# A change to a kernel

A Trainium2 kernel in raw Bass. Each change is traced through the code before it is run; then its result is given, and at the end why.

## The inputs

From the reference program:

~~~python
kernel_name = 'mk_prb_d1_jaxref_r8_0dc7c0'
_drawn_inputs = setup_inputs
def setup_inputs(seed: int=0):
    np.random.seed(seed)
    _w = jnp.asarray
    def _L0_attn_setup():
        import jax, jax.numpy as jnp
        import numpy as np
        HEADS = 16
        DIM_HEAD = 64
        RMS_EPS = 1e-12
        key = jax.random.key(seed)
        k1, k2, k3 = jax.random.split(key, 3)
        b, n, dim = (2, 256, 128)
        dim_inner = HEADS * DIM_HEAD
        x = jax.random.normal(k1, (b, n, dim), dtype=jnp.float32)
        gamma = jnp.ones((dim,), dtype=jnp.float32)
        w_qkv = jax.random.normal(k2, (dim, 3 * dim_inner), dtype=jnp.float32) * dim ** (-0.5)
        w_out = jax.random.normal(k3, (dim_inner, dim), dtype=jnp.float32) * dim_inner ** (-0.5)
        return {'x': x, 'gamma': gamma, 'w_qkv': w_qkv, 'w_out': w_out}
    _L0_attn_in = _L0_attn_setup()
    def _L0_ffn_setup():
        import jax, jax.numpy as jnp
        import numpy as np
        B, S, D, F, E = (2, 256, 128, 512, 8)
        LN_EPS = 1e-05
        def _layer_norm(x, gamma, beta):
            mu = jnp.mean(x, axis=-1, keepdims=True)
            var = jnp.mean(jnp.square(x - mu), axis=-1, keepdims=True)
            return (x - mu) * jax.lax.rsqrt(var + LN_EPS) * gamma + beta
        key = jax.random.key(seed)
        ks = jax.random.split(key, 8)
        def xavier(k, shape):
            fan_in, fan_out = (shape[-1], shape[-2])
            a = jnp.sqrt(6.0 / (fan_in + fan_out))
            return jax.random.uniform(k, shape, jnp.float32, -a, a)
        return {'tgt': jax.random.normal(ks[0], (B, S, D), jnp.float32), 'Wr': xavier(ks[1], (E, D)), 'br': jnp.zeros((E,), jnp.float32), 'W1': xavier(ks[2], (E, F, D)), 'b1': jnp.zeros((E, F), jnp.float32), 'W2': xavier(ks[3], (E, D, F)), 'b2': jnp.zeros((E, D), jnp.float32), 'gamma': jnp.ones((D,), jnp.float32), 'beta': jnp.zeros((D,), jnp.float32)}
    _L0_ffn_in = _L0_ffn_setup()
    _d = {'L0_attn_x': _L0_attn_in['x'], 'L0_attn_gamma': _L0_attn_in['gamma'], 'L0_attn_w_qkv': _L0_attn_in['w_qkv'], 'L0_attn_w_out': _L0_attn_in['w_out'], 'L0_ffn_Wr': _L0_ffn_in['Wr'], 'L0_ffn_br': _L0_ffn_in['br'], 'L0_ffn_W1': _L0_ffn_in['W1'], 'L0_ffn_b1': _L0_ffn_in['b1'], 'L0_ffn_W2': _L0_ffn_in['W2'], 'L0_ffn_b2': _L0_ffn_in['b2'], 'L0_ffn_gamma': _L0_ffn_in['gamma'], 'L0_ffn_beta': _L0_ffn_in['beta']}
    _x0 = _d['L0_attn_x']
    _d['L0_attn_x'] = jax.random.normal(jax.random.fold_in(jax.random.key(seed), 1), (4, 1024, 128), dtype=_x0.dtype)
    del _x0
    return _d
def setup_inputs(seed=0):
    import zlib
    import numpy as np
    out = dict(_drawn_inputs(seed))
    spreads = {'L0_attn_gamma': (1.0, 0.2),
     'L0_ffn_br': (0.0, 0.1),
     'L0_ffn_b1': (0.0, 0.1),
     'L0_ffn_b2': (0.0, 0.1),
     'L0_ffn_gamma': (1.0, 0.2),
     'L0_ffn_beta': (0.0, 0.1)}
    factors = {}
    for name, (base, spread) in spreads.items():
        noise = np.random.default_rng([zlib.crc32(name.encode()), seed]).standard_normal(out[name].shape)
        drawn = base * np.exp(spread * noise) if base else spread * noise
        out[name] = jnp.asarray(drawn.astype(out[name].dtype))
    for name, factor in factors.items():
        out[name] = (out[name] * factor).astype(out[name].dtype)
    return out
~~~

## The kernel

This version passes the check below. Parts that the changes do not touch are left out, as marked.

~~~python
from contextlib import ExitStack
import concourse.bass as bass
from concourse import mybir
ALU = mybir.AluOpType
ACT = mybir.ActivationFunctionType
AX_X = mybir.AxisListType.X
AX_XY = mybir.AxisListType.XY
F32 = mybir.dt.float32
F32R = mybir.dt.float32r
BF16 = mybir.dt.bfloat16
I32 = mybir.dt.int32
U32 = mybir.dt.uint32
P = 128
BANK = 512
LN_EPS = 1e-5
RMS_EPS = 1e-12
TINY = 1e-30
MASKED = -1e30
def attention_and_experts(nc, x, attn_gamma, w_qkv, w_out, w_router, b_router,
                          w1, b1, w2, b2, ffn_gamma, ffn_beta, out):
    BATCH, SEQ, D = x.shape
    EXPERTS, FF, _ = w1.shape
    HEAD = 64
    HEADS = w_out.shape[0] // HEAD
    PAIRS = HEADS // 2
    TILES = SEQ // P
    ALL_TILES = BATCH * TILES
    GROUP = BANK // P
    FT = FF // P
    SCALE = float(HEAD) ** -0.5
# ... lines 31 to 33 left out
    with ExitStack() as whole:
        def sb(ctx, name, shape, dt=F32):
            return ctx.enter_context(nc.sbuf_tensor(name, shape, dt))
        def ps(ctx, name, shape, dt=F32):
            return ctx.enter_context(nc.psum_tensor(name, shape, dt))
        def sem(name):
            return whole.enter_context(nc.semaphore(name))
        acc = sb(whole, "acc", [P, ALL_TILES, D])
# ... lines 42 to 51 left out
        REGIONS = 2
        RT = ALL_TILES // REGIONS
        REGION = 2 * RT + EXPERTS - 1
        SORTED = REGIONS * REGION
        sorted_x = nc.dram_tensor("sorted_x", [SORTED * P, D], F32).ap()
        sorted_y = nc.dram_tensor("sorted_y", [SORTED * P, D], F32).ap()
# ... lines 58 to 89 left out
        RSQRT_STEPS = 11
# ... lines 91 to 104 left out
        with ExitStack() as ph1:
            LOAD = 3
            RESULTS = 3
# ... lines 108 to 125 left out
            before = sb(ph1, "before", [P, EXPERTS, EXPERTS])
# ... lines 127 to 153 left out
            slot = sb(ph1, "slot", [P, RT, EXPERTS])
# ... lines 155 to 193 left out
            def freed(u):
                return u // 4 + 1
            UNROLL = 2 * LOAD
            FIRST = 3
            LOOPS = (SORTED - FIRST - 1) // UNROLL
# ... lines 199 to 620 left out
        wout_loaded = sem("wout_loaded")
        wqk_hi_done = sem("wqk_hi_done")
        wqk_split = sem("wqk_split")
        mask_zeroed = sem("mask_zeroed")
        attn_consts = sem("attn_consts")
# ... lines 626 to 632 left out
        p_split = sem("p_split")
# ... lines 634 to 636 left out
        scores_ready = sem("scores_ready")
        probs_ready = sem("probs_ready")
        pv_done = sem("pv_done")
        heads_out = [sem(f"heads_out{i}") for i in range(2)]
        recip_done = sem("recip_done")
        y_added = sem("y_added")
        stored = sem("stored")
        small2_loaded = sem("small2_loaded")
# ... lines 645 to 648 left out
        with ExitStack() as ph2:
# ... lines 650 to 653 left out
            v_hi = [sb(ph2, f"v_hi{i}", [P, TILES, 2, HEAD + 1], F32R) for i in range(2)]
            v_lo = [sb(ph2, f"v_lo{i}", [P, TILES, 2, HEAD], F32R) for i in range(2)]
            RING = 6
            probs = sb(ph2, "probs", [P, RING, BANK])
            p_hi = sb(ph2, "p_hi", [P, RING, BANK], F32R)
            p_lo = sb(ph2, "p_lo", [P, RING, BANK], F32R)
            heads = sb(ph2, "heads", [HEAD + 1, 2, SEQ])
            wqk_hi = sb(ph2, "wqk_hi", [P, 2, P], F32R)
            wqk_lo = sb(ph2, "wqk_lo", [P, 2, P], F32R)
            wo = sb(ph2, "wo", [HEAD + 1, 2, D + 1])
            ident16 = sb(ph2, "ident16", [P, P], BF16)
            later = sb(ph2, "later", [P, P], BF16)
            row_max = sb(ph2, "row_max", [P, 2, TILES])
            shift = sb(ph2, "shift", [GROUP, 2, P], F32R)
            rden = sb(ph2, "rden", [P, 2, 4])
            fgamma = sb(ph2, "fgamma", [P, D])
            fbeta = sb(ph2, "fbeta", [P, D])
            places = sb(ph2, "places", [P, 2 * GROUP], U32)
# ... lines 672 to 679 left out
            head_ps = ps(ph2, "head_ps", [P, SEQ])
# ... lines 681 to 683 left out
            LAST = [3, 11]
            CH = len(chunks)
            DIAG = [q0 == j * P for _, j, q0 in chunks]
            WIDTH = [(half + 1) * BANK - q0 for half, _, q0 in chunks]
            LAG = 4
            CONSTS = 7
            G = BATCH * 2
            max_parts = [(0, 0), (1, 1), (2, 0), (3, 1), (7, None), (6, None), (5, None), (4, None)]
            MAX_AT = [0, 1, 2, 3, 4, 6, 8, 10]
            PARTS = len(max_parts)
            BEFORE = [-1, -1, 0, 1, 3, 4, 5, 6]
            HALF_MAX = [3, PARTS - 1]
            assert CH % 2 == 0
            PROJECT_AT = [{0: 0, 1: 1, 3: 2, 5: 3}, {1: 4, 5: 5}]
            GATHER_AT = [(1, c) for c in (6, 7, 8, 9, 10, 11)] + [(2, c) for c in (1, 3, 5)]
            COMBINE_AT = [(g, c) for g in (3, 4, 5) for c in (0, 2, 3, 6, 7, 10, 11)][:10 + RSQRT_STEPS]
            COMBINE_STEPS = 11 + RSQRT_STEPS
            Y_AT = [6, 9, 10]
            y_units = [(0, 3), (3, 3), (6, 2)]
            CUT = 11
            MISC_KINDS = ("project", "shift", "y")
            TAKEN_LATER = {"project_lo": "project", "add": "y"}
            def beside(g, c, last):
                order, at = [], g * CH + c
                final = G if last else 2 * G
                if g < final:
                    order.append(("score", g, c))
                if g + 1 < final and c in MAX_AT:
                    order.append(("max", g + 1, MAX_AT.index(c)))
                if c in PROJECT_AT[g % 2] and (g // 2 + 1) * 2 < final:
                    order.append(("project", g // 2 + 1, PROJECT_AT[g % 2][c]))
                    order.append(("project_lo", *order[-1][1:]))
                if g and g < final and c in Y_AT:
                    order.append(("y", g - 1, Y_AT.index(c)))
                    order.append(("add", g - 1, Y_AT.index(c)))
                if g + 1 < final and c == 7:
                    order.append(("shift", g + 1, 0))
                if g < final and c == 1:
                    order.append(("shift", g, 1))
                if (g, c) in GATHER_AT:
                    order.append(("gather", GATHER_AT.index((g, c)), 0))
                if (g, c) in COMBINE_AT:
                    order.append(("combine", COMBINE_AT.index((g, c)), 0))
                if g == G - 3 and c == 10 and not last:
                    order.append(("weights", 0, 0))
                if at >= LAG:
                    order.append(("pv", (at - LAG) // CH, (at - LAG) % CH))
                return order
            def numbered(order, n):
                out_, place = [], {}
                for o in order:
                    if o[0] in MISC_KINDS:
                        place[o] = n
                        out_.append((*o, n))
                        n += 1
                    elif o[0] in TAKEN_LATER:
                        out_.append((*o, place[(TAKEN_LATER[o[0]], *o[1:])]))
                    else:
                        out_.append((*o, None))
                return out_
            def misc_units(order):
                return [o[:3] for o in order if o[0] in MISC_KINDS]
            before_loop = ([(kind, 0, n) for n in range(6) for kind in ("project", "project_lo")]
                           + [("max", 0, m) for m in range(PARTS)]
                           + [("shift", 0, 0)])
            for c in range(CUT):
                before_loop += beside(0, c, False)
            before_loop = numbered(before_loop, 0)
            first_units = misc_units(before_loop)
            MISC0 = len(first_units)
            def plan(last):
                order = []
                for at in range(CUT, G * CH + (LAG if last else CUT)):
                    order += beside(at // CH, at % CH, last)
                if last:
                    order += [(kind, G - 1, n) for n in range(len(y_units)) for kind in ("y", "add")]
                return numbered(order, MISC0)
            MISC = len(misc_units(plan(False)))
            assert MISC % 2 == 0
            def n_max(hp, g, m):
                return hp * (G * PARTS) + (g * PARTS + m)
            def n_chunk(hp, g, c):
                return hp * (G * CH) + (g * CH + c)
            def n_misc(hp, u):
                return hp * MISC + u
            def n_half(hp, g, half):
                return hp * (G * 2) + (g * 2 + half)
            def n_y(hp, g, n):
                return hp * (G * len(y_units)) + (g * len(y_units) + n)
            def n_batch(hp, p):
                return hp * BATCH + p
            def run(walk, eng):
                walk(0, before_loop, False)
                with eng.Fori(0, PAIRS - 1) as hp:
                    walk(hp, plan(False), False)
                walk(PAIRS - 1, plan(True), True)
            with nc.Block() as block:
                @block.sync
                def _(sp):
                    def out_weights(hp):
                        src = w_out.rearrange("(h s c) d -> c h s d", s=2, c=HEAD)
                        sp.dma_start(wo[0:HEAD, :, 0:D], src[:, bass.ds(hp, 1)].rearrange("c h s d -> c (h s) d")
                                     ).then_inc(wout_loaded, 16)
                    def copies(hp, p):
                        i = p % 2
                        sp.wait_ge(hi_done, n_batch(hp, p) * 8 + 8)
                        for s in range(2):
                            k_hi, q_hi = k_a[i][s][0:HEAD, :].bitcast(F32), q_a[i][s][0:HEAD, :].bitcast(F32)
                            sp.dma_start(k_a[i][s][HEAD:P, :].bitcast(F32), k_hi).then_inc(copies_done, 16)
                            sp.dma_start(q_b[i][s][0:HEAD, :].bitcast(F32), q_hi).then_inc(copies_done, 16)
                    sp.dma_start(fgamma[:], ffn_gamma.partition_broadcast(P)).then_inc(small2_loaded, 16)
                    sp.dma_start(fbeta[:], ffn_beta.partition_broadcast(P)).then_inc(small2_loaded, 16)
                    sp.wait_ge(attn_consts, 1)
                    out_weights(0)
                    def lay_shift(hp, g, half):
                        sp.wait_ge(shift_turned, n_half(hp, g, half) + 1)
                        row = q_b[g // 2 % 2][g % 2][HEAD:HEAD + 1, half * BANK:(half + 1) * BANK]
                        sp.dma_start(row.bitcast(F32).rearrange("o (t p) -> o t p", p=P),
                                     shift[:, half].bitcast(F32)).then_inc(shift_done[half], 16)
                    def walk(hp, order, last):
                        for o in order:
                            if o[0] == "shift":
                                lay_shift(hp, o[1], o[2])
                            if o[0] == "project" and o[2] == 3:
                                copies(hp, o[1])
                            if o[0] == "gather" and o[1] == 0:
                                sp.wait_ge(group_taken, hp + 1)
                                sp.dma_start(x_row[:], x_tiles[:, bass.ds(hp * GROUP, GROUP)]).then_inc(x_again, 16)
                            if o[0] == "project" and o[1] == BATCH - 1 and o[2] == 5 and not last:
                                sp.wait_ge(misc_ready, n_misc(hp, o[3]) + 1)
                                qkv_weights(sp, hp + 1)
                            if o[0] == "y" and o[1:3] == (G - 1, len(y_units) - 1) and not last:
                                sp.wait_ge(misc_ready, n_misc(hp, o[3]) + 1)
                                out_weights(hp + 1)
                        if last:
                            sp.wait_ge(comb_step, PAIRS * COMBINE_STEPS)
                            for p in range(BATCH):
                                sp.wait_ge(y_added, n_y(hp, 2 * p + 1, len(y_units) - 1) + 3)
                                sp.dma_start(out_tiles[:, p * TILES:(p + 1) * TILES],
                                             acc[:, p * TILES:(p + 1) * TILES]).then_inc(stored, 16)
                            sp.wait_ge(stored, 16 * BATCH)
                    run(walk, sp)
                @block.gpsimd
                def _(pool):
                    pool.memset(wo[:], 0.0).then_inc(mask_zeroed, 1)
                    for i in range(2):
                        pool.memset(v_hi[i][:, :, :, HEAD:HEAD + 1].bitcast(F32), 1.0).then_inc(mask_zeroed, 1)
                    pool.memset(later[:], 0.0).then_inc(mask_zeroed, 1)
                    pool.wait_ge(mask_zeroed, 4)
                    pool.memset(wo[HEAD:HEAD + 1, :, D:D + 1], 1.0).then_inc(attn_consts, 1)
                    n = 1
                    for i in range(2):
                        for s in range(2):
                            pool.wait_ge(attn_consts, n)
                            pool.memset(k_b[i][s][HEAD:HEAD + 1, :].bitcast(F32), 1.0).then_inc(attn_consts, 1)
                            n += 1
                    pool.wait_ge(attn_consts, n)
                    pool.tensor_copy(ident16[:], ident[:]).then_inc(attn_consts, 1)
                    pool.affine_select(out=later[:], in_=later[:], pattern=[[1, P]], compare_op=ALU.is_ge,
                                       fill=MASKED, base=0, channel_multiplier=-1).then_inc(attn_consts, 1)
                    pool.wait_ge(attn_consts, CONSTS)
                    def walk(hp, order, last):
                        for o in order:
                            if o[0] == "gather" and o[1]:
                                n = o[1] - 1
                                pool.wait_ge(group_taken, hp + 1)
                                pool.sem_inc(waited, 1)
                                pool.indirect_dma_start(
                                    two_y[:, n], None, sorted_y,
                                    bass.IndirectOffsetOnAxis(ap=places[:, n:n + 1], axis=0)).then_inc(gathered, 16)
                            if o[0] != "score":
                                continue
                            _, g, c, _ = o
                            slot = (g * CH + c) % RING
                            pool.wait_ge(probs_ready, n_chunk(hp, g, c) + 1 + 2)
                            w = WIDTH[c]
                            pool.tensor_tensor(p_lo[:, slot, 0:w], probs[:, slot, 0:w],
                                               p_hi[:, slot, 0:w].bitcast(F32),
                                               ALU.subtract).then_inc(p_split, 1)
                    run(walk, pool)
                @block.scalar
                def _(act):
                    act.sem_inc(probs_ready, 2)
                    act.sem_inc(heads_out[0], 1)
                    act.sem_inc(heads_out[1], 1)
                    def w_hi(hp):
                        act.wait_ge(qkv_loaded, hp * 16 + 16)
                        act.activation(wqk_hi[:], w_raw[:, 0:2], ACT.Copy).then_inc(wqk_hi_done, 1)
                    def project(hp, p, n, u):
                        i = p % 2
                        act.wait_ge(misc_ready, n_misc(hp, u) + 1)
                        src = misc_ps[u % 2]
                        if n < 4:
                            dst, cols = (q_a, k_a)[n // 2][i], slice(n % 2 * BANK, (n % 2 + 1) * BANK)
                            for s in range(2):
                                act.activation(dst[s][0:HEAD, cols], src[s * HEAD:(s + 1) * HEAD, :],
                                               ACT.Copy).then_inc(hi_done, 1)
                        else:
                            t = (n - 4) * GROUP
                            act.activation(v_hi[i][:, t:t + GROUP, :, 0:HEAD],
                                           src[:].rearrange("p (t s c) -> p t s c", s=2, c=HEAD),
                                           ACT.Copy).then_inc(v_hi_done, 1)
# ... lines 886 to 890 left out
                    def walk(hp, order, last):
                        for o in order:
                            kind, g, c, u = o
                            if kind == "score":
                                half, j, q0 = chunks[c]
                                width = (half + 1) * BANK - q0
                                act.wait_ge(scores_ready, n_chunk(hp, g, c) + 1)
                                act.wait_ge(pv_done, n_chunk(hp, g, c) + 1)
                                for p in (probs, p_hi):
                                    ins = act.activation(p[:, (g * CH + c) % RING, 0:width],
                                                         score_ps[(g * CH + c) % 2][:, 0:width], ACT.Exp,
                                                         scale=SCALE)
                                ins.then_inc(probs_ready, 1)
                            elif kind == "project":
                                project(hp, g, c, u)
                            elif kind == "weights":
                                w_hi(hp + 1)
                            elif kind == "shift":
                                shifts(hp, g, c, u)
                            elif kind == "pv" and c in LAST:
                                half = LAST.index(c)
                                cols = slice(half * BANK, (half + 1) * BANK)
                                act.wait_ge(pv_done, n_chunk(hp, g, c) + 1 + RING)
                                act.activation(heads[:, g % 2, cols], head_ps[0:HEAD + 1, cols],
                                               ACT.Copy).then_inc(heads_out[half], 1)
                    run(walk, act)
                @block.vector
                def _(dve):
                    def w_lo(hp):
                        dve.wait_ge(wqk_hi_done, hp + 1)
                        dve.tensor_tensor(wqk_lo[:], w_raw[:, 0:2], wqk_hi[:].bitcast(F32),
                                          ALU.subtract).then_inc(wqk_split, 1)
                    def project(hp, p, n, u):
                        i = p % 2
                        if n >= 4:
                            t = (n - 4) * GROUP
                            dve.wait_ge(v_hi_done, n_batch(hp, p) * 2 + (n - 3))
                            dve.tensor_tensor(v_lo[i][:, t:t + GROUP],
                                              misc_ps[u % 2][:].rearrange("p (t s c) -> p t s c", s=2, c=HEAD),
                                              v_hi[i][:, t:t + GROUP, :, 0:HEAD].bitcast(F32),
                                              ALU.subtract).then_inc(v_done, 1)
                            return
                        cols = slice(n % 2 * BANK, (n % 2 + 1) * BANK)
                        src = misc_ps[u % 2]
                        for s in range(2):
                            dve.wait_ge(hi_done, n_batch(hp, p) * 8 + (n * 2 + s + 1))
                            hi = (q_a, k_a)[n // 2][i][s][0:HEAD, cols].bitcast(F32)
                            lo = q_a[i][s][HEAD:P, cols] if n < 2 else k_b[i][s][0:HEAD, cols]
                            ins = dve.tensor_tensor(lo, src[s * HEAD:(s + 1) * HEAD, :], hi, ALU.subtract)
                        ins.then_inc(lo_done, 1)
# ... lines 941 to 948 left out
                    def combine(hp, part):
# ... lines 950 to 987 left out
                        else:
                            dve.tensor_tensor(x_row[:], x_row[:], fbeta[:].unsqueeze(1).broadcast_to(over),
                                              ALU.add).then_inc(comb_step, 1)
                            dve.wait_ge(comb_step, hp * COMBINE_STEPS + (part + 1))
                            ins = dve.tensor_tensor(acc[:, toks], acc[:, toks], x_row[:], ALU.add)
                        ins.then_inc(comb_step, 1)
                    def denominators(hp, g, n, u):
                        t0, tiles = y_units[n]
                        src = misc_ps[u % 2][:, 0:tiles * (D + 1)].rearrange("p (t d) -> p t d", t=tiles)
                        dve.wait_ge(misc_ready, n_misc(hp, u) + 1)
                        dve.reciprocal(rden[:, u % 2, 0:tiles], src[:, :, D]).then_inc(recip_done, 1)
                    def add_y(hp, g, n, u):
                        t0, tiles = y_units[n]
                        src = misc_ps[u % 2][:, 0:tiles * (D + 1)].rearrange("p (t d) -> p t d", t=tiles)
                        dve.wait_ge(recip_done, n_y(hp, g, n) + 1)
                        for t in range(tiles):
                            row = acc[:, g // 2 * TILES + t0 + t]
                            ins = dve.scalar_tensor_tensor(out=row, in0=src[:, t, 0:D], scalar=rden[:, u % 2, t:t + 1],
                                                           in1=row, op0=ALU.mult, op1=ALU.add)
                        ins.then_inc(y_added, 1)
                    dve.sem_inc(pv_done, RING)
                    dve.sem_inc(y_added, 2)
                    w_lo(0)
                    def walk(hp, order, last):
                        for o in order:
                            kind, g, c, u = o
                            if kind == "max":
                                maximum(hp, g, c)
                            elif kind == "project_lo":
                                project(hp, g, c, u)
                            elif kind == "weights":
                                w_lo(hp + 1)
                            elif kind == "y":
                                denominators(hp, g, c, u)
                            elif kind == "add":
                                add_y(hp, g, c, u)
                            elif kind == "gather" and g == 0:
                                dve.tensor_copy(places[:].rearrange("p (n q) -> p n q", n=2),
                                                slots[:, :, bass.ds(hp * GROUP, GROUP)]).then_inc(group_taken, 1)
                            elif kind == "combine":
                                combine(hp, g)
                    run(walk, dve)
                @block.tensor
                def _(pe):
                    def misc_read(hp, kind, g, n):
                        if kind == "project" and n < 4:
                            pe.wait_ge(lo_done, n_batch(hp, g) * 4 + (n + 1))
                        elif kind == "project":
                            pe.wait_ge(v_done, n_batch(hp, g) * 2 + (n - 3))
                        elif kind == "shift":
                            pe.wait_ge(shift_turned, n_half(hp, g, n) + 1)
                        else:
                            pe.wait_ge(y_added, n_y(hp, g, n) + 3)
                    def misc_bank(hp, u):
                        if u >= 2:
                            misc_read(hp, *units[u - 2])
                        if 0 <= u - MISC0 < 2:
                            kind, g, n = misc_units(plan(False))[u - MISC0 - 2]
                            misc_read(hp, kind, g - (BATCH if kind == "project" else G), n)
                        return misc_ps[u % 2]
                    def project(hp, p, n, u):
                        toks = (p % BATCH) * SEQ
                        dst = misc_bank(hp, u)
                        if n < 4:
                            w = n // 2
                            cols = slice(toks + n % 2 * BANK, toks + (n % 2 + 1) * BANK)
                            if n == 0:
                                pe.wait_ge(wqk_split, hp + (p // BATCH + 1))
                            pe.matmul(dst[:], wqk_hi[:, w], nT_hi[:, cols], start=True, stop=False)
                            pe.matmul(dst[:], wqk_hi[:, w], nT_lo[:, cols], start=False, stop=False)
                            ins = pe.matmul(dst[:], wqk_lo[:, w], nT_hi[:, cols], start=False, stop=True)
                        else:
                            for q in range(GROUP):
                                t0 = toks + ((n - 4) * GROUP + q) * P
                                ins = pe.matmul(dst[:, q * P:(q + 1) * P], nT[:, t0:t0 + P], w_raw[:, 2],
                                                start=True, stop=True)
                        ins.then_inc(misc_ready, 1)
# ... lines 1065 to 1091 left out
                    def score(hp, g, c):
# ... lines 1093 to 1097 left out
                        if g == 0 and c == 0:
                            pe.wait_ge(attn_consts, CONSTS)
                        if j == 0:
                            pe.wait_ge(shift_done[half], hp * (16 * G) + (16 * g + 16))
                        pe.matmul(dst, k_a[i][s][:, keys], q_a[i][s][:, qs], start=True, stop=False)
                        ins = pe.matmul(dst, k_b[i][s][:, keys], q_b[i][s][:, qs], start=False, stop=not DIAG[c])
                        if DIAG[c]:
                            ins = pe.matmul(dst[:, 0:P], ident16[:], later[:], start=False, stop=True)
                        ins.then_inc(scores_ready, 1)
                    def values(hp, g, c):
                        half, j, q0 = chunks[c]
                        i, s = g // 2 % 2, g % 2
                        width = (half + 1) * BANK - q0
                        pe.wait_ge(p_split, n_chunk(hp, g, c) + 1)
                        if j == 0:
                            pe.wait_ge(heads_out[half], hp * G + (g + 1))
                        if c == 0:
                            pe.wait_ge(v_done, n_batch(hp, g // 2) * 2 + 2)
                        slot, cols = (g * CH + c) % RING, slice(q0, (half + 1) * BANK)
                        pe.matmul(head_ps[0:HEAD + 1, cols], v_hi[i][:, j, s], p_hi[:, slot, 0:width],
                                  start=(j == 0), stop=False)
                        pe.matmul(head_ps[0:HEAD, cols], v_lo[i][:, j, s], p_hi[:, slot, 0:width],
                                  start=False, stop=False)
                        pe.matmul(head_ps[0:HEAD + 1, cols], v_hi[i][:, j, s], p_lo[:, slot, 0:width],
                                  start=False, stop=c in LAST).then_inc(pv_done, 1)
                    def project_out(hp, g, n, u):
                        t0, tiles = y_units[n]
                        dst = misc_bank(hp, u)
                        if n == 0:
                            pe.wait_ge(heads_out[0], hp * G + (g + 2))
                            pe.wait_ge(heads_out[1], hp * G + (g + 2))
                            if g == 0:
                                pe.wait_ge(wout_loaded, hp * 16 + 16)
                        for t in range(tiles):
                            q0 = (t0 + t) * P
                            ins = pe.matmul(dst[:, t * (D + 1):(t + 1) * (D + 1)], heads[:, g % 2, q0:q0 + P],
                                            wo[:, g % 2], start=True, stop=True)
                        ins.then_inc(misc_ready, 1)
                    units = []
                    def walk(hp, order, last):
                        units[:] = first_units + ([] if order is before_loop else misc_units(order))
                        for kind, g, c, u in order:
                            if kind == "score":
                                score(hp, g, c)
                            elif kind == "max":
                                max_scores_of(hp, g, c)
                            elif kind == "project":
                                project(hp, g, c, u)
                            elif kind == "shift":
                                shifts(hp, g, c, u)
                            elif kind == "pv":
                                values(hp, g, c)
                            elif kind == "y":
                                project_out(hp, g, c, u)
                    run(walk, pe)
_INS = ['L0_attn_x', 'L0_attn_gamma', 'L0_attn_w_qkv', 'L0_attn_w_out', 'L0_ffn_Wr', 'L0_ffn_br', 'L0_ffn_W1',
        'L0_ffn_b1', 'L0_ffn_W2', 'L0_ffn_b2', 'L0_ffn_gamma', 'L0_ffn_beta']
_OUTS = [((4, 1024, 128), 'float32')]
def kernel(**inputs):
# ... lines 1157 to 1162 left out
    for name in _INS:
        a = _np.ascontiguousarray(inputs[name])
        arrays[f"in_{name}_dram"] = a
        args.append(nc.dram_tensor(f"in_{name}_dram", a.shape, _mybir.dt.from_np(a.dtype), kind="ExternalInput").ap())
    for i, (shape, dtype) in enumerate(_OUTS):
        dt = _mybir.dt.from_np(_np.dtype(dtype))
        args.append(nc.dram_tensor(f"out_{i}_dram", shape, dt, kind="ExternalOutput").ap())
# ... lines 1170 to 1174 left out
~~~

## The check

Each version is built for the chip and then run in the instruction-level simulator with its race detector on. The run must end, and the outputs must be finite and agree with the reference within bounds. A version can fail by a data race, a semaphore race, a deadlock, NaN or inf, wrong values, a read of memory that it has not written, or a refusal by the build. The simulator fills memory that was never written with NaN and refuses most reads of bytes that still belong to an earlier tile.

## Change 1, to the kernel above

~~~diff
--- before.py
+++ after.py
@@ -637,8 +637,12 @@
         scores_ready = sem("scores_ready")
         probs_ready = sem("probs_ready")
         pv_done = sem("pv_done")
-        heads_out = [sem(f"heads_out{i}") for i in range(2)]
-        recip_done = sem("recip_done")
+        raw_out = sem("raw_out")
+        den_folded = [sem(f"den_folded{i}") for i in range(2)]
+        inverted = sem("inverted")
+        inv_stored = [sem(f"inv_stored{i}") for i in range(2)]
+        scale_spread = [sem(f"scale_spread{i}") for i in range(2)]
+        normalised = sem("normalised")
         y_added = sem("y_added")
         stored = sem("stored")
         small2_loaded = sem("small2_loaded")
@@ -654,18 +658,24 @@
             v_hi = [sb(ph2, f"v_hi{i}", [P, TILES, 2, HEAD + 1], F32R) for i in range(2)]
             v_lo = [sb(ph2, f"v_lo{i}", [P, TILES, 2, HEAD], F32R) for i in range(2)]
             RING = 6
-            probs = sb(ph2, "probs", [P, RING, BANK])
+            PROBS = 4
+            probs = sb(ph2, "probs", [P, PROBS, BANK])
             p_hi = sb(ph2, "p_hi", [P, RING, BANK], F32R)
             p_lo = sb(ph2, "p_lo", [P, RING, BANK], F32R)
-            heads = sb(ph2, "heads", [HEAD + 1, 2, SEQ])
+            raw = sb(ph2, "raw", [HEAD + 1, 2, BANK])
+            heads = sb(ph2, "heads", [P, 2, SEQ])
+            FOLD = 16
+            den = sb(ph2, "den", [FOLD, 2, BANK // FOLD])
+            inv = sb(ph2, "inv", [FOLD, 2, BANK // FOLD])
+            scale = sb(ph2, "scale", [HEAD, 2, BANK])
+            inv_rows = nc.dram_tensor("inv_rows", [2, BANK], F32).ap()
             wqk_hi = sb(ph2, "wqk_hi", [P, 2, P], F32R)
             wqk_lo = sb(ph2, "wqk_lo", [P, 2, P], F32R)
-            wo = sb(ph2, "wo", [HEAD + 1, 2, D + 1])
+            wo = sb(ph2, "wo", [P, D])
             ident16 = sb(ph2, "ident16", [P, P], BF16)
             later = sb(ph2, "later", [P, P], BF16)
             row_max = sb(ph2, "row_max", [P, 2, TILES])
             shift = sb(ph2, "shift", [GROUP, 2, P], F32R)
-            rden = sb(ph2, "rden", [P, 2, 4])
             fgamma = sb(ph2, "fgamma", [P, D])
             fbeta = sb(ph2, "fbeta", [P, D])
             places = sb(ph2, "places", [P, 2 * GROUP], U32)
@@ -686,7 +696,7 @@
             DIAG = [q0 == j * P for _, j, q0 in chunks]
             WIDTH = [(half + 1) * BANK - q0 for half, _, q0 in chunks]
             LAG = 4
-            CONSTS = 7
+            CONSTS = 6
             G = BATCH * 2
             max_parts = [(0, 0), (1, 1), (2, 0), (3, 1), (7, None), (6, None), (5, None), (4, None)]
             MAX_AT = [0, 1, 2, 3, 4, 6, 8, 10]
@@ -698,9 +708,8 @@
             GATHER_AT = [(1, c) for c in (6, 7, 8, 9, 10, 11)] + [(2, c) for c in (1, 3, 5)]
             COMBINE_AT = [(g, c) for g in (3, 4, 5) for c in (0, 2, 3, 6, 7, 10, 11)][:10 + RSQRT_STEPS]
             COMBINE_STEPS = 11 + RSQRT_STEPS
-            Y_AT = [6, 9, 10]
-            y_units = [(0, 3), (3, 3), (6, 2)]
-            CUT = 11
+            Y_AT = {(0, 6): 0, (1, 1): 1}
+            CUT = 14
             MISC_KINDS = ("project", "shift", "y")
             TAKEN_LATER = {"project_lo": "project", "add": "y"}
             def beside(g, c, last):
@@ -713,9 +722,13 @@
                 if c in PROJECT_AT[g % 2] and (g // 2 + 1) * 2 < final:
                     order.append(("project", g // 2 + 1, PROJECT_AT[g % 2][c]))
                     order.append(("project_lo", *order[-1][1:]))
-                if g and g < final and c in Y_AT:
-                    order.append(("y", g - 1, Y_AT.index(c)))
-                    order.append(("add", g - 1, Y_AT.index(c)))
+                if g >= 2 and g < final and (g % 2, c) in Y_AT:
+                    order.append(("y", g // 2 - 1, Y_AT[g % 2, c]))
+                    order.append(("add", g // 2 - 1, Y_AT[g % 2, c]))
+                if (at - 6) >= 0 and (at - 6) // CH < final and (at - 6) % CH in LAST:
+                    order.append(("invert", (at - 6) // CH, LAST.index((at - 6) % CH)))
+                if (at - 10) >= 0 and (at - 10) // CH < final and (at - 10) % CH in LAST:
+                    order.append(("normalise", (at - 10) // CH, LAST.index((at - 10) % CH)))
                 if g + 1 < final and c == 7:
                     order.append(("shift", g + 1, 0))
                 if g < final and c == 1:
@@ -726,7 +739,7 @@
                     order.append(("combine", COMBINE_AT.index((g, c)), 0))
                 if g == G - 3 and c == 10 and not last:
                     order.append(("weights", 0, 0))
-                if at >= LAG:
+                if at >= LAG and (at - LAG) // CH < final:
                     order.append(("pv", (at - LAG) // CH, (at - LAG) % CH))
                 return order
             def numbered(order, n):
@@ -747,16 +760,16 @@
                            + [("max", 0, m) for m in range(PARTS)]
                            + [("shift", 0, 0)])
             for c in range(CUT):
-                before_loop += beside(0, c, False)
+                before_loop += beside(c // CH, c % CH, False)
             before_loop = numbered(before_loop, 0)
             first_units = misc_units(before_loop)
             MISC0 = len(first_units)
             def plan(last):
                 order = []
-                for at in range(CUT, G * CH + (LAG if last else CUT)):
+                for at in range(CUT, G * CH + CUT):
                     order += beside(at // CH, at % CH, last)
                 if last:
-                    order += [(kind, G - 1, n) for n in range(len(y_units)) for kind in ("y", "add")]
+                    order += [(kind, BATCH - 1, n) for n in range(2) for kind in ("y", "add")]
                 return numbered(order, MISC0)
             MISC = len(misc_units(plan(False)))
             assert MISC % 2 == 0
@@ -768,8 +781,8 @@
                 return hp * MISC + u
             def n_half(hp, g, half):
                 return hp * (G * 2) + (g * 2 + half)
-            def n_y(hp, g, n):
-                return hp * (G * len(y_units)) + (g * len(y_units) + n)
+            def n_y(hp, p, n):
+                return hp * (BATCH * 2) + (p * 2 + n)
             def n_batch(hp, p):
                 return hp * BATCH + p
             def run(walk, eng):
@@ -781,9 +794,18 @@
                 @block.sync
                 def _(sp):
                     def out_weights(hp):
-                        src = w_out.rearrange("(h s c) d -> c h s d", s=2, c=HEAD)
-                        sp.dma_start(wo[0:HEAD, :, 0:D], src[:, bass.ds(hp, 1)].rearrange("c h s d -> c (h s) d")
-                                     ).then_inc(wout_loaded, 16)
+                        sp.dma_start(wo[:], w_out[bass.ds(hp * P, P), :]).then_inc(wout_loaded, 16)
+                    def fold_denominator(hp, g, half):
+                        sp.wait_ge(raw_out, n_half(hp, g, half) + 1)
+                        sp.dma_start(den[:, half], raw[HEAD:HEAD + 1, half].rearrange("o (f n) -> o f n", f=FOLD)
+                                     ).then_inc(den_folded[half], 16)
+                    def spread_inverse(hp, g, half):
+                        sp.wait_ge(inverted, n_half(hp, g, half) + 1)
+                        sp.dma_start(inv_rows[half].rearrange("(f n) -> f n", f=FOLD), inv[:, half]
+                                     ).then_inc(inv_stored[half], 16)
+                        sp.wait_ge(inv_stored[half], hp * (16 * G) + (16 * g + 16))
+                        sp.dma_start(scale[:, half], inv_rows[half].partition_broadcast(HEAD)
+                                     ).then_inc(scale_spread[half], 16)
                     def copies(hp, p):
                         i = p % 2
                         sp.wait_ge(hi_done, n_batch(hp, p) * 8 + 8)
@@ -793,7 +815,6 @@
                             sp.dma_start(q_b[i][s][0:HEAD, :].bitcast(F32), q_hi).then_inc(copies_done, 16)
                     sp.dma_start(fgamma[:], ffn_gamma.partition_broadcast(P)).then_inc(small2_loaded, 16)
                     sp.dma_start(fbeta[:], ffn_beta.partition_broadcast(P)).then_inc(small2_loaded, 16)
-                    sp.wait_ge(attn_consts, 1)
                     out_weights(0)
                     def lay_shift(hp, g, half):
                         sp.wait_ge(shift_turned, n_half(hp, g, half) + 1)
@@ -812,29 +833,30 @@
                             if o[0] == "project" and o[1] == BATCH - 1 and o[2] == 5 and not last:
                                 sp.wait_ge(misc_ready, n_misc(hp, o[3]) + 1)
                                 qkv_weights(sp, hp + 1)
-                            if o[0] == "y" and o[1:3] == (G - 1, len(y_units) - 1) and not last:
+                            if o[0] == "pv" and o[2] in LAST:
+                                fold_denominator(hp, o[1], LAST.index(o[2]))
+                            if o[0] == "invert":
+                                spread_inverse(hp, o[1], o[2])
+                            if o[0] == "y" and o[1:3] == (BATCH - 1, 1) and not last:
                                 sp.wait_ge(misc_ready, n_misc(hp, o[3]) + 1)
                                 out_weights(hp + 1)
                         if last:
                             sp.wait_ge(comb_step, PAIRS * COMBINE_STEPS)
                             for p in range(BATCH):
-                                sp.wait_ge(y_added, n_y(hp, 2 * p + 1, len(y_units) - 1) + 3)
+                                sp.wait_ge(y_added, n_y(hp, p, 1) + 3)
                                 sp.dma_start(out_tiles[:, p * TILES:(p + 1) * TILES],
                                              acc[:, p * TILES:(p + 1) * TILES]).then_inc(stored, 16)
                             sp.wait_ge(stored, 16 * BATCH)
                     run(walk, sp)
                 @block.gpsimd
                 def _(pool):
-                    pool.memset(wo[:], 0.0).then_inc(mask_zeroed, 1)
                     for i in range(2):
                         pool.memset(v_hi[i][:, :, :, HEAD:HEAD + 1].bitcast(F32), 1.0).then_inc(mask_zeroed, 1)
                     pool.memset(later[:], 0.0).then_inc(mask_zeroed, 1)
-                    pool.wait_ge(mask_zeroed, 4)
-                    pool.memset(wo[HEAD:HEAD + 1, :, D:D + 1], 1.0).then_inc(attn_consts, 1)
-                    n = 1
+                    pool.wait_ge(mask_zeroed, 3)
+                    n = 0
                     for i in range(2):
                         for s in range(2):
-                            pool.wait_ge(attn_consts, n)
                             pool.memset(k_b[i][s][HEAD:HEAD + 1, :].bitcast(F32), 1.0).then_inc(attn_consts, 1)
                             n += 1
                     pool.wait_ge(attn_consts, n)
@@ -857,15 +879,13 @@
                             slot = (g * CH + c) % RING
                             pool.wait_ge(probs_ready, n_chunk(hp, g, c) + 1 + 2)
                             w = WIDTH[c]
-                            pool.tensor_tensor(p_lo[:, slot, 0:w], probs[:, slot, 0:w],
+                            pool.tensor_tensor(p_lo[:, slot, 0:w], probs[:, (g * CH + c) % PROBS, 0:w],
                                                p_hi[:, slot, 0:w].bitcast(F32),
                                                ALU.subtract).then_inc(p_split, 1)
                     run(walk, pool)
                 @block.scalar
                 def _(act):
                     act.sem_inc(probs_ready, 2)
-                    act.sem_inc(heads_out[0], 1)
-                    act.sem_inc(heads_out[1], 1)
                     def w_hi(hp):
                         act.wait_ge(qkv_loaded, hp * 16 + 16)
                         act.activation(wqk_hi[:], w_raw[:, 0:2], ACT.Copy).then_inc(wqk_hi_done, 1)
@@ -896,8 +916,10 @@
                                 width = (half + 1) * BANK - q0
                                 act.wait_ge(scores_ready, n_chunk(hp, g, c) + 1)
                                 act.wait_ge(pv_done, n_chunk(hp, g, c) + 1)
-                                for p in (probs, p_hi):
-                                    ins = act.activation(p[:, (g * CH + c) % RING, 0:width],
+                                if order is not before_loop or g * CH + c >= PROBS:
+                                    act.wait_ge(p_split, n_chunk(hp, g, c) - PROBS + 1)
+                                for p, ring in ((probs, PROBS), (p_hi, RING)):
+                                    ins = act.activation(p[:, (g * CH + c) % ring, 0:width],
                                                          score_ps[(g * CH + c) % 2][:, 0:width], ACT.Exp,
                                                          scale=SCALE)
                                 ins.then_inc(probs_ready, 1)
@@ -911,8 +933,9 @@
                                 half = LAST.index(c)
                                 cols = slice(half * BANK, (half + 1) * BANK)
                                 act.wait_ge(pv_done, n_chunk(hp, g, c) + 1 + RING)
-                                act.activation(heads[:, g % 2, cols], head_ps[0:HEAD + 1, cols],
-                                               ACT.Copy).then_inc(heads_out[half], 1)
+                                act.wait_ge(normalised, n_half(hp, g, half) + 1)
+                                act.activation(raw[:, half], head_ps[0:HEAD + 1, cols],
+                                               ACT.Copy).then_inc(raw_out, 1)
                     run(walk, act)
                 @block.vector
                 def _(dve):
@@ -991,22 +1014,23 @@
                             dve.wait_ge(comb_step, hp * COMBINE_STEPS + (part + 1))
                             ins = dve.tensor_tensor(acc[:, toks], acc[:, toks], x_row[:], ALU.add)
                         ins.then_inc(comb_step, 1)
-                    def denominators(hp, g, n, u):
-                        t0, tiles = y_units[n]
-                        src = misc_ps[u % 2][:, 0:tiles * (D + 1)].rearrange("p (t d) -> p t d", t=tiles)
+                    def invert(hp, g, half):
+                        dve.wait_ge(den_folded[half], hp * (16 * G) + (16 * g + 16))
+                        dve.reciprocal(inv[:, half], den[:, half]).then_inc(inverted, 1)
+                    def normalise(hp, g, half):
+                        cols = slice(half * BANK, (half + 1) * BANK)
+                        i, s = g // 2 % 2, g % 2
+                        dve.wait_ge(scale_spread[half], hp * (16 * G) + (16 * g + 16))
+                        dve.tensor_tensor(heads[s * HEAD:(s + 1) * HEAD, i, cols], raw[0:HEAD, half], scale[:, half],
+                                          ALU.mult).then_inc(normalised, 1)
+                    def add_y(hp, p, n, u):
+                        toks = slice(p * TILES + n * GROUP, p * TILES + (n + 1) * GROUP)
                         dve.wait_ge(misc_ready, n_misc(hp, u) + 1)
-                        dve.reciprocal(rden[:, u % 2, 0:tiles], src[:, :, D]).then_inc(recip_done, 1)
-                    def add_y(hp, g, n, u):
-                        t0, tiles = y_units[n]
-                        src = misc_ps[u % 2][:, 0:tiles * (D + 1)].rearrange("p (t d) -> p t d", t=tiles)
-                        dve.wait_ge(recip_done, n_y(hp, g, n) + 1)
-                        for t in range(tiles):
-                            row = acc[:, g // 2 * TILES + t0 + t]
-                            ins = dve.scalar_tensor_tensor(out=row, in0=src[:, t, 0:D], scalar=rden[:, u % 2, t:t + 1],
-                                                           in1=row, op0=ALU.mult, op1=ALU.add)
-                        ins.then_inc(y_added, 1)
+                        dve.tensor_tensor(acc[:, toks], misc_ps[u % 2][:].rearrange("p (t d) -> p t d", t=GROUP),
+                                          acc[:, toks], ALU.add).then_inc(y_added, 1)
                     dve.sem_inc(pv_done, RING)
                     dve.sem_inc(y_added, 2)
+                    dve.sem_inc(normalised, 2)
                     w_lo(0)
                     def walk(hp, order, last):
                         for o in order:
@@ -1017,8 +1041,10 @@
                                 project(hp, g, c, u)
                             elif kind == "weights":
                                 w_lo(hp + 1)
-                            elif kind == "y":
-                                denominators(hp, g, c, u)
+                            elif kind == "invert":
+                                invert(hp, g, c)
+                            elif kind == "normalise":
+                                normalise(hp, g, c)
                             elif kind == "add":
                                 add_y(hp, g, c, u)
                             elif kind == "gather" and g == 0:
@@ -1043,7 +1069,7 @@
                             misc_read(hp, *units[u - 2])
                         if 0 <= u - MISC0 < 2:
                             kind, g, n = misc_units(plan(False))[u - MISC0 - 2]
-                            misc_read(hp, kind, g - (BATCH if kind == "project" else G), n)
+                            misc_read(hp, kind, g - (G if kind == "shift" else BATCH), n)
                         return misc_ps[u % 2]
                     def project(hp, p, n, u):
                         toks = (p % BATCH) * SEQ
@@ -1104,13 +1130,13 @@
                         if DIAG[c]:
                             ins = pe.matmul(dst[:, 0:P], ident16[:], later[:], start=False, stop=True)
                         ins.then_inc(scores_ready, 1)
-                    def values(hp, g, c):
+                    def values(hp, g, c, started):
                         half, j, q0 = chunks[c]
                         i, s = g // 2 % 2, g % 2
                         width = (half + 1) * BANK - q0
                         pe.wait_ge(p_split, n_chunk(hp, g, c) + 1)
-                        if j == 0:
-                            pe.wait_ge(heads_out[half], hp * G + (g + 1))
+                        if j == 0 and (started or g):
+                            pe.wait_ge(raw_out, n_half(hp, g, half) - 1)
                         if c == 0:
                             pe.wait_ge(v_done, n_batch(hp, g // 2) * 2 + 2)
                         slot, cols = (g * CH + c) % RING, slice(q0, (half + 1) * BANK)
@@ -1120,18 +1146,15 @@
                                   start=False, stop=False)
                         pe.matmul(head_ps[0:HEAD + 1, cols], v_hi[i][:, j, s], p_lo[:, slot, 0:width],
                                   start=False, stop=c in LAST).then_inc(pv_done, 1)
-                    def project_out(hp, g, n, u):
-                        t0, tiles = y_units[n]
+                    def project_out(hp, p, n, u):
                         dst = misc_bank(hp, u)
-                        if n == 0:
-                            pe.wait_ge(heads_out[0], hp * G + (g + 2))
-                            pe.wait_ge(heads_out[1], hp * G + (g + 2))
-                            if g == 0:
-                                pe.wait_ge(wout_loaded, hp * 16 + 16)
-                        for t in range(tiles):
-                            q0 = (t0 + t) * P
-                            ins = pe.matmul(dst[:, t * (D + 1):(t + 1) * (D + 1)], heads[:, g % 2, q0:q0 + P],
-                                            wo[:, g % 2], start=True, stop=True)
+                        pe.wait_ge(normalised, n_half(hp, 2 * p + 1, n) + 3)
+                        if p == 0 and n == 0:
+                            pe.wait_ge(wout_loaded, hp * 16 + 16)
+                        for t in range(GROUP):
+                            q0 = (n * GROUP + t) * P
+                            ins = pe.matmul(dst[:, t * D:(t + 1) * D], heads[:, p % 2, q0:q0 + P], wo[:],
+                                            start=True, stop=True)
                         ins.then_inc(misc_ready, 1)
                     units = []
                     def walk(hp, order, last):
@@ -1146,7 +1169,7 @@
                             elif kind == "shift":
                                 shifts(hp, g, c, u)
                             elif kind == "pv":
-                                values(hp, g, c)
+                                values(hp, g, c, order is not before_loop)
                             elif kind == "y":
                                 project_out(hp, g, c, u)
                     run(walk, pe)
~~~

### Trace

1. Hunks in order:
- Semaphores: `heads_out` and `recip_done` go. `raw_out`, `den_folded[2]`, `inverted`, `inv_stored[2]`, `scale_spread[2]` and `normalised` come.
- Buffers: `probs` ring 6→4. `raw`, `den`, `inv`, `scale` and DRAM `inv_rows` are new. `heads` becomes [P,2,SEQ], `wo` becomes [P,D], `rden` goes.
- `CONSTS` 7→6, `Y_AT` is a dict, `CUT` 11→14.
- `beside` places y per batch, plus invert (lag 6) and normalise (lag 10). pv is bounded by `final`.
- `before_loop`, `plan`, `n_y`: new ranges and numbering.
- SP: new `out_weights`, `fold_denominator`, `spread_inverse`, one y trigger, final wait.
- Pool: `wo` memsets removed, `probs` index % 4.
- ACT: new `p_split` wait; evacuates into `raw`.
- DVE: `invert`, `normalise`, `add_y`.
- PE: `misc_bank` shift, `raw_out` wait, `project_out` with K=128.

2. Plan numbers. BATCH=4, G=8, CH=12, PAIRS=8. `before_loop` covers at=0..13 and `plan` at=14..109. invert(g,0) falls at 12g+9 and (g,1) at 12g+17; normalise at 12g+13 and 12g+21. The prologue holds invert(0,0) at 9 and normalise(0,0) at 13. The loop body runs from (0,1) to (8,0), at 105 and 109, so the next pair's first unit is handed on exactly once. In the last plan `final`=8 drops g=8; invert(7,1) at 101 and normalise(7,1) at 105 remain. y(p,0) is at 12(2p+2)+6 and y(p,1) at 12(2p+3)+1; y(3,1) sits at 109, the last step. The last plan appends y(3,0) and y(3,1). Every unit appears once.

3. Misc numbering. Prologue units: six projects, shift(0,0), project(1,0), project(1,1), shift(0,1), project(1,2), project(1,3), shift(1,0), project(1,4), shift(1,1). That is 15 = MISC0. The body has 24+16+8 = 48, even, so bank parity survives a trip. Does u=15 find the right previous reader? The body ends project(5,4), y(3,1), shift(9,1), while the prologue ends project(1,4), shift(1,1). For u=15 `units[13]` waits on the project, and the extra read takes entry [-2]: y with 3-BATCH=-1, so `y_added` ≥ 8hp-2+1+3 = 8hp+2. After y(3,1) of pair hp-1 the count is 2+8hp. For hp=0 the initial 2 meets it. u=16 takes shift with 9-8=1. Both banks are guarded.

4. `normalised` starts at 2; after half-index k it is k+3. ACT waits ≥ k+1 before overwriting `raw[:, half]`, which is index k-2, the same half of head g-1. That normalise waited on `scale_spread`, hence on the inverse and on `den_folded`, so the fold DMA has also finished reading `raw`. `project_out` waits n_half(hp,2p+1,n)+3, exactly normalise(2p+1,n). normalise(2p,n) precedes it on DVE, whose queue the Trainium skill's PSUM page calls strict FIFO. All 128 rows are therefore present.

5. `heads` reuse: can normalise(2p+4,0), at 24p+61, overwrite a slot that PE still reads? add(p,1), at 24p+37 on the same engine, waits `misc_ready` of that very matmul group, and add(p,0) came earlier. Ordered.

6. DMA chain. fold(g,half) writes `den` after `raw_out`, which implies normalise(g-1,half) and so invert(g-1,half): the old `den` has been read. invert(g+1,half) overwrites `inv` after normalise(g,half) (12g+13 against 12g+21 for half 0), which required the DRAM store and the broadcast to land. spread(g+1) overwrites `inv_rows` and `scale` only after `inverted` of a later DVE instruction. The store and the load through DRAM are separated by `sp.wait_ge(inv_stored[half], ...)`, as the Trainium skill's DMA page demands: a dependent DMA waits for the full count. With one sem per half, only one DMA per sem is outstanding, so 16(g+1) cannot be met early.

7. `head_ps`: values(j=0) waits `raw_out` ≥ k-1, i.e. index k-2 has been evacuated. For g=1, half 0: k=2, value 1. The first two uses in the prologue skip the wait, and no loop trip begins a j=0 chunk of g=0 (at=14 is pv chunk 10). The halves lie in different banks, so ACT reading half 0 while PE writes half 1 is no collision.

8. `probs` ring: chunk k waits `p_split` ≥ k-3, meaning Pool has finished chunk k-4, the previous user of slot k%4. 96%4=0, so slots persist across trips. Chunks 0..3 skip it. `p_hi` and `p_lo` keep the ring of six under `pv_done`.

9. Deadlock? No new wait may close a cycle. pv(g,3) evacuates at 12g+7, needing normalise(g-1,0) at 12g+1. values(g,4) at 12g+8 needs raw(g-1,1) at 12g+3. invert at 12g+9 needs the fold at 12g+7. SP blocks in spread at 12g+9 on DVE at the same step, and DVE's need from SP is the earlier fold. y(p,0) at 12(2p+2)+6 needs a normalise at +1; y(p,1) needs +9 of the preceding head. At 109 add(3,1) precedes normalise(8,0), and PE's y needs only step 105. No cycle in the printed waits.

10. `acc` after the lost `recip_done` wait. The last printed combine step writes `acc[:, toks]` at step 71 (its `toks` is left out). Could add(2,0) at 78 read it with nothing between? PE's y(2,0) waits for normalise(5,0), issued at 73, after the combine, on the same FIFO; add then waits `misc_ready`. That wait returns through PE and covers the write. Earlier adds precede combine, whose final step waits on its own later `comb_step`.

11. `wo` now equals 128 contiguous rows hp*128..: row s*64+c, matching `heads[s*HEAD...]`. Every byte comes from the DMA, so the removed memset is not needed. The reload waits for y(3,1). Pool constants: four memsets, the copy and the select make 6 = CONSTS; `mask_zeroed` counts 3.

12. Legality. `normalise` reads two SBUF inputs at partition 0 and writes at 0 or 64; the inputs share a quadrant. `add_y` has one PSUM input. The output matmul fills 4*128=512 columns, one bank. `den` gets [1,16,32] into [16,32], with dim 0 carrying the partitions, the mirror image of `lay_shift`.

13. Space: changes are -4096 (probs) +4096 (raw) +512 (den, inv) +4096 (scale) -520 (wo) -32 (rden) = +4056 bytes per partition. The sizes of several buffers are left out, so the total cannot be formed; this stays the residual doubt.

14. Values: dividing each head by its row sum before the output product is algebraically the old division after it. The fold order (f n) is inverted by the same split into `inv_rows`, so each column meets its own inverse.

15. Forecast: a pass. The riskiest new access is `raw` overwritten by ACT while the fold DMA and `normalise` read it; `act.wait_ge(normalised, n_half(hp, g, half) + 1)` closes it. What is left is SBUF room and the unprinted helpers.

Verdict before the run: it passes the check (chance of passing: 86 in 100).

### Result

The version passed the check. It also gave the right result on a Trainium2 chip.

## Why change 1 passed

A near version deadlocked:

~~~text
DeadlockException: Deadlock detected!
simulate(): machine quiescent with 15 timeline(s) still parked — deadlock:
  Core 0: ACT waits for DVE, DVE waits for SP, SP waits for ACT.
  The program has branches, so an instruction said to be still to come may never run.
  Core 0: ACT is stuck at I-4149 (Activation, kernel.py:937): normalised (Sem172) is 3 and must be >= 4. DVE I-5680 (TensorTensor, kernel.py:1024) would add 1, but comes 1 instruction after I-5678, where DVE is stuck; 30 more instructions would add to it.
  Core 0: DVE is stuck at I-5678 (Reciprocal, kernel.py:1019): den_folded0 (Sem165) is 16 and must be >= 32. SP I-2905 (DMACopy, kernel.p
~~~

From that version to this one:

~~~diff
--- before.py
+++ after.py
@@ -740,5 +740,5 @@
                 if g == G - 3 and c == 10 and not last:
                     order.append(("weights", 0, 0))
-                if at >= LAG:
+                if at >= LAG and (at - LAG) // CH < final:
                     order.append(("pv", (at - LAG) // CH, (at - LAG) % CH))
                 return order
@@ -934,5 +934,5 @@
                                 cols = slice(half * BANK, (half + 1) * BANK)
                                 act.wait_ge(pv_done, n_chunk(hp, g, c) + 1 + RING)
-                                act.wait_ge(normalised, n_half(hp, g, half) + 2)
+                                act.wait_ge(normalised, n_half(hp, g, half) + 1)
                                 act.activation(raw[:, half], head_ps[0:HEAD + 1, cols],
                                                ACT.Copy).then_inc(raw_out, 1)
~~~

The single `raw` slot per half could most easily have locked up: ACT must not refill it until DVE has multiplied the previous head's copy. `act.wait_ge(normalised, n_half(hp, g, half) + 1)` asks for exactly that. `normalised` starts at 2, so half-index k waits for k+1, which the multiply of index k-2 (same half, head g-1) reaches.

The near version asked for `+ 2`, which is index k-1, the other half. The message shows ACT needing 4 with 3 present: index 2, head 1, half 0. The missing increment is normalise(0,1), placed at step 21. ACT's evacuation is at step 19, and in step 21 `beside` puts invert(1,0) ahead of normalise(0,1). That reciprocal waits for `den_folded0` >= 32, whose fold DMA waits on SP for the `raw_out` that ACT has not yet given. This is the printed cycle ACT, DVE, SP.

With `+ 1`, the need is 3, given by normalise(0,0) at step 13. In general normalise(g-1,0) is at 12g+1 and the evacuation at 12g+7. For half 1 it is 12g+9 against 12g+15.

The deciding rule is that a wait may only name an increment that its engine issues ahead of the waits depending on it. It comes from the code and the message.

The trace in hindsight. Steps 4 and 9 decided it: step 4 ties the wait to index k-2, and step 9 sets the evacuation at 12g+7 against normalise at 12g+1, the six-step margin that the near version lost. Step 9 prints that margin for half 0 only; half 1 recounts to the same six. Step 10 rested on the left-out `toks`, and step 13 could not form the SBUF total; the passing build settles the room, and the chip result shows no harm there.

To carry over. When a staging buffer is split by halves and one counter covers both, check that the wait before a refill counts the last reader of that same half, then place that increment against the waits ahead of it on its engine.
